# A change to a kernel

A Trainium2 kernel in raw Bass. Each change is traced through the code before it is run; then its result is given, and at the end why.

## The kernel

This version passes the check below. Parts that the changes do not touch are left out, as marked.

~~~python
from contextlib import ExitStack
import concourse.bass as bass
from concourse import mybir
F32 = mybir.dt.float32
F32R = mybir.dt.float32r
I32 = mybir.dt.int32
ACT = mybir.ActivationFunctionType
ALU = mybir.AluOpType
P = 128
LORA_SCALE = 0.5
class Tile:
    def __init__(self, pair, offset):
        self.pair, self.offset = pair, offset
        self.parity = offset % 2
    def __add__(self, n):
        return Tile(self.pair, self.offset + n)
    def __sub__(self, n):
        return Tile(self.pair, self.offset - n)
    def times(self, k, plus=0):
        return self.pair * (2 * k) + (k * self.offset + plus)
    def of_parity(self, k):
        return self.pair * k + k * (self.offset // 2 + 1)
def build(nc, x_rows, x_cols, w_gu, w_down, a_all, b_all, w_mix, idx_lora, idx_mix, out):
    TILES, _, H = x_rows.shape
    HC = H // P
    F = w_gu.shape[3]
    SAMPLES = 4
    ROWS = P // SAMPLES
    RANK = b_all.shape[1]
    SR = SAMPLES * RANK
    NS = 3
    SW = (SR + F) // NS
    starts = [max(0, SW * j - SR) for j in range(NS)]
    widths = [SW * (j + 1) - SR - starts[j] for j in range(NS)]
    assert NS * SW == SR + F and SW % 2 == 0 and SW <= 512
    FC = -(-F // P)
    chunk_rows = [min(P, F - P * k) for k in range(FC)]
    batches = [range(0, starts[1] // P), range(starts[1] // P, starts[2] // P), range(starts[2] // P, FC)]
    BATCH = max(len(b) for b in batches)
    AGU = HC * 2 * RANK
    AD = FC * RANK
    BD0 = 2 * F
    BROW = 2 * F + H
    STAGE = 2 * H
    HH = H // 2
    assert 2 * SR == P and 2 * max(widths) <= STAGE and HH + SR <= 512
    with ExitStack() as ctx:
        def sb(name, shape, dt=F32):
            return ctx.enter_context(nc.sbuf_tensor(name, shape, dt))
        def bank(name):
            return ctx.enter_context(nc.psum_tensor(name, [P, 512], F32))
        def sem(name):
            return ctx.enter_context(nc.semaphore(name))
        wgu_hi = sb("wgu_hi", [P, 2, HC, SR + F], F32R)
        wgu_lo = sb("wgu_lo", [P, 2, HC, SR + F], F32R)
        wd_hi = sb("wd_hi", [P, FC, H + SR], F32R)
        wd_lo = sb("wd_lo", [P, FC, H + SR], F32R)
        stage = sb("stage", [P, 2, STAGE])
        a_raw = sb("a_raw", [P, 2, SAMPLES, AGU + AD])
        b_raw = sb("b_raw", [P, BROW])
        b_gu = sb("b_gu", [P, 2, F], F32R)
# ... lines 62 to 68 left out
        xr = sb("xr", [P, 2, H])
        h_hi = sb("h_hi", [P, H], F32R)
        h_lo = sb("h_lo", [P, H], F32R)
        act_sb = sb("act_sb", [P, F])
# ... lines 73 to 79 left out
        tdt_lo = sb("tdt_lo", [P, P], F32R)
        own = sb("own", [P, SR])
        ident = sb("ident", [P, P])
        idx = sb("idx", [1, 2, idx_lora.shape[0]], I32)
        gu_ps = [bank(f"gu_ps{n}") for n in range(3)]
        d_banks = ctx.enter_context(nc.psum_tensor("d_banks", [P, 2, 512], F32))
        d_ps = d_banks[:, :, 0:HH]
# ... lines 87 to 89 left out
        t_bank = bank("t_bank")
        tt_ps = t_bank[:, 0:2 * P].rearrange("p (g n) -> p g n", g=2)
        tdt_ps = t_bank[:, 2 * P:3 * P]
        idx_ld = sem("idx_ld")
        w_ld = [sem(f"w_ld{n}") for n in range(3)]
        xt_ld = sem("xt_ld")
        a_ld = [sem(f"a_ld{n}") for n in range(2)]
        b_ld = [sem(f"b_ld{n}") for n in range(2)]
# ... lines 98 to 104 left out
        mix_zero = sem("mix_zero")
        w_hi_done = sem("w_hi_done")
        w_done = sem("w_done")
        xt_hi_done = sem("xt_hi_done")
        xt_done = sem("xt_done")
        agu_hi_done = sem("agu_hi_done")
        agu_done = sem("agu_done")
# ... lines 112 to 142 left out
        pieces = []
        for j in range(NS):
            for g in range(2):
                for c in range(0, HC, 2):
                    fs = slice(starts[j], starts[j] + widths[j])
                    ws = slice(SR + starts[j], SR + starts[j] + widths[j])
                    pieces.append((wgu_hi[:, g, c:c + 2, ws], wgu_lo[:, g, c:c + 2, ws],
                                   w_gu[g, c:c + 2, :, fs].rearrange("c p f -> p c f"), P, 2, widths[j]))
        GU_PIECES = len(pieces)
        for k in range(0, FC, 2):
            n = min(2, FC - k)
            r = chunk_rows[k] if n == 1 else P
            pieces.append((wd_hi[0:r, k:k + n, 0:H], wd_lo[0:r, k:k + n, 0:H],
                           w_down[k:k + n, 0:r, :].rearrange("c p f -> p c f"), r, n, H))
        def slot(n):
            _, _, _, r, c, w = pieces[n]
            flat = xr[:, :, :].rearrange("p a f -> p (a f)") if n % 3 == 2 else stage[:, n % 3, :]
            return flat[0:r, 0:c * w].rearrange("p (c f) -> p c f", c=c)
        def piece_of(g, j, c):
            return (j * 2 + g) * (HC // 2) + c // 2
        def b_half(tile):
            return (slice(0, SR), slice(SR, P)) if tile.parity == 0 else (slice(SR, P), slice(0, SR))
        def gu_cols(j):
            return slice(starts[j], starts[j] + widths[j])
        def gu_out(j, g):
            return gu_ps[(2 * j + g) % 3][:, SW - widths[j]:SW]
        def a_gu_to(w):
            return w[:, :, :, 0:SR].rearrange("p g c (s r) -> p s (g c) r", s=SAMPLES)
        def a_gu_from(tile):
            return a_raw[:, tile.parity, :, 0:AGU].rearrange("p s (n r) -> p s n r", r=RANK)
        def a_down_to(w):
            return w[:, :, H:].rearrange("p k (s r) -> p s k r", s=SAMPLES)
        def a_down_from(tile):
            return a_raw[:, tile.parity, :, AGU:].rearrange("p s (k r) -> p s k r", r=RANK)
        block = ctx.enter_context(nc.Block())
        @block.sync
        def _(sp):
            def load_xt(tile, first=False):
                at = sp.snap(tile.times(1))
                if not first:
                    sp.wait_ge(xt_done, tile.times(1))
                sp.dma_start(xt_raw[:], x_cols[bass.ds(at, 1)].rearrange("a p c n -> p (a c) n")
                             ).then_inc(xt_ld, 16)
            def load_a(tile, first=False):
                which = [sp.value_load(idx[0:1, 0, bass.ds(tile.times(SAMPLES, s), 1)], min_val=0,
                                       max_val=a_all.shape[0] - 1) for s in range(SAMPLES)]
                if not first:
                    sp.wait_ge(ad_done, tile.times(1, -1))
                for s in range(SAMPLES):
                    sp.dma_start(a_raw[:, tile.parity, s, :],
                                 a_all[bass.ds(which[s], 1)].rearrange("a p n -> (a p) n")
                                 ).then_inc(a_ld[tile.parity], 16)
            def load_b(tile, first=False):
                which = [sp.value_load(idx[0:1, 0, bass.ds(tile.times(SAMPLES, s), 1)], min_val=0,
                                       max_val=b_all.shape[0] - 1) for s in range(SAMPLES)]
                if not first:
                    sp.wait_ge(bd_done, tile.times(1, -1))
                for s in range(SAMPLES):
                    at = SR * tile.parity + RANK * s
                    sp.dma_start(b_raw[at:at + RANK, :],
                                 b_all[bass.ds(which[s], 1)].rearrange("a r n -> (a r) n")
                                 ).then_inc(b_ld[tile.parity], 16)
            def load_mix(tile, first=False):
                which = [sp.value_load(idx[0:1, 1, bass.ds(tile.times(SAMPLES, s), 1)], min_val=0,
                                       max_val=w_mix.shape[0] - 1) for s in range(SAMPLES)]
                if not first:
                    sp.wait_ge(mix_done, tile.times(1))
                for s in range(SAMPLES):
                    rs = slice(ROWS * s, ROWS * (s + 1))
                    sp.dma_start(mix_raw[rs, rs], w_mix[bass.ds(which[s], 1)].rearrange("a c d -> (a c) d")
                                 ).then_inc(mix_ld, 16)
            def load_x(tile, first=False):
                at = sp.snap(tile.times(1))
                if not first:
                    sp.wait_ge(stored[tile.parity], (tile - 2).of_parity(16))
                sp.dma_start(xr[:, tile.parity, :], x_rows[bass.ds(at, 1)].rearrange("a p h -> (a p) h")
                             ).then_inc(x_ld[tile.parity], 16)
            def store(tile):
                at = sp.snap(tile.times(1))
                sp.wait_ge(out_done, tile.times(1, 1))
                sp.dma_start(out[bass.ds(at, 1)].rearrange("a p h -> (a p) h"), xr[:, tile.parity, :]
                             ).then_inc(stored[tile.parity], 16)
            def load_piece(n):
                if n >= 3:
                    sp.wait_ge(w_done, n - 2)
                sp.dma_start(slot(n), pieces[n][2]).then_inc(w_ld[n % 3], 16)
            sp.dma_start(idx[0:1, 0, :], idx_lora.rearrange("(a n) -> a n", a=1)).then_inc(idx_ld, 16)
            sp.dma_start(idx[0:1, 1, :], idx_mix.rearrange("(a n) -> a n", a=1)).then_inc(idx_ld, 16)
            t0 = Tile(0, 0)
            load_xt(t0, first=True)
            sp.wait_ge(idx_ld, 32)
            load_a(t0, first=True)
            for n in range(0, 6):
                load_piece(n)
            load_b(t0, first=True)
            for n in range(6, 8):
                load_piece(n)
            load_xt(t0 + 1)
            load_a(t0 + 1, first=True)
            for n in range(8, 12):
                load_piece(n)
            load_b(t0 + 1, first=True)
            for n in range(12, len(pieces)):
                load_piece(n)
            sp.wait_ge(mix_zero, 1)
            load_mix(t0, first=True)
            load_xt(t0 + 2)
            sp.wait_ge(w_done, len(pieces))
            load_x(t0, first=True)
            load_a(t0 + 2)
            load_b(t0 + 2)
            def step(i, more=True, head=False):
                if more:
                    load_xt(i + 2)
                load_mix(i)
                if more:
                    load_a(i + 2)
                load_x(i, first=head)
                if more:
                    load_b(i + 2)
                store(i - 1)
# ... lines 264 to 271 left out
            for tile in (last - 1, last):
                sp.wait_ge(stored[tile.parity], tile.of_parity(16))
        @block.gpsimd
        def _(pool):
            nc.gpsimd.memset(ident[:], 0.0).then_inc(zeroed, 1)
            pool.wait_ge(zeroed, 1)
            nc.gpsimd.affine_select(out=ident[:], in_=ident[:], compare_op=ALU.not_equal, fill=1.0, base=0,
                                    pattern=[[-1, P]], channel_multiplier=1).then_inc(consts, 1)
            nc.gpsimd.memset(mix_raw[:], 0.0).then_inc(mix_zero, 1)
        @block.scalar
        def _(act):
            def hi(dst, src):
                return nc.scalar.activation(dst, src, ACT.Copy)
            def weights(n):
                act.wait_ge(w_ld[n % 3], 16 * (n // 3 + 1))
                hi(pieces[n][0], slot(n)).then_inc(w_hi_done, 1)
            def xt(tile, first=False):
                act.wait_ge(xt_ld, tile.times(16, 16))
                if not first:
                    act.wait_ge(up_mm, tile.times(NS, -NS))
                hi(xt_hi[:, tile.parity], xt_raw[:]).then_inc(xt_hi_done, 1)
            def a_gu(tile, first=False):
                act.wait_ge(a_ld[tile.parity], tile.of_parity(16 * SAMPLES))
                if not first:
                    act.wait_ge(t_mm, tile.times(1))
                hi(a_gu_to(wgu_hi), a_gu_from(tile)).then_inc(agu_hi_done, 1)
            def a_down(tile, first=False):
                act.wait_ge(a_ld[tile.parity], tile.of_parity(16 * SAMPLES))
                if not first:
                    act.wait_ge(dn_mm, tile.times(NS))
                hi(a_down_to(wd_hi), a_down_from(tile)).then_inc(ad_hi_done, 1)
            def b_slice(tile, j, first=False):
                half, _ = b_half(tile)
                act.wait_ge(b_ld[tile.parity], tile.of_parity(16 * SAMPLES))
                if not first:
                    act.wait_ge(up_mm, tile.times(NS, j + 1 - NS))
                hi(b_gu[half, :, gu_cols(j)],
                   b_raw[half, 0:2 * F].rearrange("p (g f) -> p g f", g=2)[:, :, gu_cols(j)]
                   ).then_inc(b_hi_done, 1)
            def b_down(tile, first=False):
                half, _ = b_half(tile)
                act.wait_ge(b_ld[tile.parity], tile.of_parity(16 * SAMPLES))
                if not first:
                    act.wait_ge(d_mm, tile.times(1))
                hi(b_dn[half, :], b_raw[half, BD0:]).then_inc(bd_hi_done, 1)
            def mix(tile, first=False):
                act.wait_ge(mix_ld, tile.times(16 * SAMPLES, 16 * SAMPLES))
                if not first:
                    act.wait_ge(mix_mm, tile.times(1))
                hi(mix_hi[:], mix_raw[:]).then_inc(mix_hi_done, 1)
            def silu(tile, j, first=False):
                q = tile.times(NS, j)
                act.wait_ge(gate_mm, q + 1)
                if not first:
                    act.wait_ge(at_mm, tile.times(NS, -1 if j == 0 else 0))
                nc.scalar.activation(act_sb[:, gu_cols(j)], gu_out(j, 0), ACT.Silu).then_inc(silu_done, 1)
            def act_t(tile, b, first=False):
                s = (tile.parity * NS + b) % 2
                act.wait_ge(at_mm, tile.times(NS, b + 1))
                if not (first and b < 2):
                    act.wait_ge(dn_mm, tile.times(NS, b - 1))
                n = len(batches[b])
                full = n if chunk_rows[batches[b][-1]] == P else n - 1
                last = hi(at_hi[:, s, 0:full, :], tr_ps[:, 0:full * P].rearrange("p (c n) -> p c n", n=P))
                if full < n:
                    r = chunk_rows[-1]
                    last = hi(at_hi[0:r, s, full, :], tr_ps[0:r, full * P:n * P])
                last.then_inc(at_hi_done, 1)
            def t_t(tile):
                act.wait_ge(tt_mm, tile.times(1, 1))
                hi(tt_hi[:], tt_ps).then_inc(tt_hi_done, 1)
            def td_t(tile, first=False):
                act.wait_ge(tdt_mm, tile.times(1, 1))
                if not first:
                    act.wait_ge(d_mm, tile.times(1))
                hi(tdt_hi[:], tdt_ps).then_inc(tdt_hi_done, 1)
            def h_part(tile, first=False):
                act.wait_ge(h_done, tile.times(1, 1))
                if not first:
                    act.wait_ge(mix_mm, tile.times(1))
                hi(h_hi[:], xr[:, tile.parity, :]).then_inc(h_hi_done, 1)
            def step(i, prev=True, nxt=True, head=False, second=False):
                if nxt:
                    xt(i + 1, first=head)
                if prev:
                    mix(i - 1, first=second)
                    act_t(i - 1, 2)
                t_t(i)
                if nxt:
                    a_gu(i + 1)
                silu(i, 0, first=head)
                silu(i, 1, first=head)
                if head:
                    for n in range(8, GU_PIECES):
                        weights(n)
                if nxt:
                    b_slice(i + 1, 0)
                act_t(i, 0, first=head)
                if head:
                    for n in range(GU_PIECES, GU_PIECES + 2):
                        weights(n)
                a_down(i, first=head)
                if nxt:
                    b_slice(i + 1, 1)
                if prev:
                    td_t(i - 1, first=second)
                if head:
                    for n in range(GU_PIECES + 2, GU_PIECES + 4):
                        weights(n)
                silu(i, 2, first=head)
                act_t(i, 1, first=head)
                if head:
                    for n in range(GU_PIECES + 4, len(pieces)):
                        weights(n)
                if prev:
                    h_part(i - 1, first=second)
                if nxt:
                    b_slice(i + 1, 2)
                b_down(i, first=head)
            t0 = Tile(0, 0)
            xt(t0, first=True)
            a_gu(t0, first=True)
            for n in range(0, 6):
                weights(n)
            for j in range(NS):
                b_slice(t0, j, first=True)
            for n in range(6, 8):
                weights(n)
            step(t0, prev=False, head=True)
            step(t0 + 1, second=True)
            with act.Fori(1, (TILES - 2) // 2) as pair:
                step(Tile(pair, 0))
# ... lines 404 to 412 left out
        def _(dve):
            def lo(dst, src, his):
                return nc.vector.tensor_tensor(dst, src, his.bitcast(F32), ALU.subtract)
            def weights(n):
                dve.wait_ge(w_hi_done, n + 1)
                lo(pieces[n][1], slot(n), pieces[n][0]).then_inc(w_done, 1)
            def xt(tile):
                dve.wait_ge(xt_hi_done, tile.times(1, 1))
                lo(xt_lo[:, tile.parity], xt_raw[:], xt_hi[:, tile.parity]).then_inc(xt_done, 1)
            def a_gu(tile):
                dve.wait_ge(agu_hi_done, tile.times(1, 1))
                lo(a_gu_to(wgu_lo), a_gu_from(tile), a_gu_to(wgu_hi)).then_inc(agu_done, 1)
            def a_down(tile):
                dve.wait_ge(ad_hi_done, tile.times(1, 1))
                lo(a_down_to(wd_lo), a_down_from(tile), a_down_to(wd_hi)).then_inc(ad_done, 1)
            def b_slice(tile, j):
                half, other = b_half(tile)
                dve.wait_ge(b_hi_done, tile.times(NS, j + 1))
                lo(b_gu[other, :, gu_cols(j)],
                   b_raw[half, 0:2 * F].rearrange("p (g f) -> p g f", g=2)[:, :, gu_cols(j)],
                   b_gu[half, :, gu_cols(j)]).then_inc(b_done, 1)
            def b_down(tile):
                half, other = b_half(tile)
                dve.wait_ge(bd_hi_done, tile.times(1, 1))
                lo(b_dn[other, :], b_raw[half, BD0:], b_dn[half, :]).then_inc(bd_done, 1)
            def mix(tile):
                dve.wait_ge(mix_hi_done, tile.times(1, 1))
                lo(mix_lo[:], mix_raw[:], mix_hi[:]).then_inc(mix_done, 1)
            def mul(tile, j):
                dve.wait_ge(silu_done, tile.times(NS, j + 1))
                dve.wait_ge(up_mm, tile.times(NS, j + 1))
                s = act_sb[:, gu_cols(j)]
                nc.vector.tensor_tensor(s, gu_out(j, 1), s, ALU.mult).then_inc(mul_done, 1)
            def act_t(tile, b):
                s = (tile.parity * NS + b) % 2
                dve.wait_ge(at_hi_done, tile.times(NS, b + 1))
                n = len(batches[b])
                full = n if chunk_rows[batches[b][-1]] == P else n - 1
                last = lo(at_lo[:, s, 0:full, :], tr_ps[:, 0:full * P].rearrange("p (c n) -> p c n", n=P),
                          at_hi[:, s, 0:full, :])
                if full < n:
                    r = chunk_rows[-1]
                    last = lo(at_lo[0:r, s, full, :], tr_ps[0:r, full * P:n * P], at_hi[0:r, s, full, :])
                last.then_inc(at_done, 1)
            def t_mask(tile, first=False):
                dve.wait_ge(t_mm, tile.times(1, 1))
                if not first:
                    dve.wait_ge(tt_mm, tile.times(1))
                for g in range(2):
                    for d in range(2):
                        last = nc.vector.tensor_tensor(t_own[:, g, d, :], gu_ps[g][:, 0:SR], own[:], ALU.mult)
                last.then_inc(t_done, 1)
            def td_mask(tile, first=False):
                dve.wait_ge(dn_mm, tile.times(NS, NS))
                if not first:
                    dve.wait_ge(tdt_mm, tile.times(1))
                for d in range(2):
                    last = nc.vector.tensor_tensor(td_own[:, d, :], td_ps, own[:], ALU.mult)
                last.then_inc(td_done, 1)
            def t_t(tile):
                dve.wait_ge(tt_hi_done, tile.times(1, 1))
                lo(tt_lo[:], tt_ps, tt_hi[:]).then_inc(tt_done, 1)
            def td_t(tile):
                dve.wait_ge(tdt_hi_done, tile.times(1, 1))
                lo(tdt_lo[:], tdt_ps, tdt_hi[:]).then_inc(tdt_done, 1)
            def h_sum(tile):
                dve.wait_ge(d_mm, tile.times(1, 1))
                dve.wait_ge(x_ld[tile.parity], tile.of_parity(16))
                rows = xr[:, tile.parity, :].rearrange("p (a n) -> p a n", a=2)
                nc.vector.tensor_tensor(rows, d_ps, rows, ALU.add).then_inc(h_done, 1)
            def h_part(tile):
                dve.wait_ge(h_hi_done, tile.times(1, 1))
                lo(h_lo[:], xr[:, tile.parity, :], h_hi[:]).then_inc(h_split, 1)
            def out_sum(tile):
                dve.wait_ge(mix_mm, tile.times(1, 1))
                nc.vector.tensor_tensor(xr[:, tile.parity, :], mix_ps, xr[:, tile.parity, :],
                                        ALU.add).then_inc(out_done, 1)
            def step(i, prev=True, nxt=True, head=False, second=False):
                if nxt:
                    xt(i + 1)
                if prev:
                    mix(i - 1)
                    act_t(i - 1, 2)
                t_mask(i, first=head)
                t_t(i)
                if nxt:
                    a_gu(i + 1)
                if prev:
                    td_mask(i - 1, first=second)
                mul(i, 0)
                if head:
                    for n in range(8, GU_PIECES):
                        weights(n)
                if nxt:
                    b_slice(i + 1, 0)
                mul(i, 1)
                act_t(i, 0)
                if head:
                    for n in range(GU_PIECES, GU_PIECES + 2):
                        weights(n)
                a_down(i)
                if nxt:
                    b_slice(i + 1, 1)
                if prev:
                    td_t(i - 1)
                if head:
                    for n in range(GU_PIECES + 2, GU_PIECES + 4):
                        weights(n)
                if prev:
                    h_sum(i - 1)
                act_t(i, 1)
                if head:
                    for n in range(GU_PIECES + 4, len(pieces)):
                        weights(n)
                if prev:
                    h_part(i - 1)
                mul(i, 2)
                if nxt:
                    b_slice(i + 1, 2)
                b_down(i)
                if prev:
                    out_sum(i - 1)
            nc.vector.memset(own[:], 0.0).then_inc(own_zero, 1)
            dve.wait_ge(own_zero, 1)
            for s in range(SAMPLES):
                nc.vector.memset(own[ROWS * s:ROWS * (s + 1), RANK * s:RANK * (s + 1)], LORA_SCALE
                                 ).then_inc(own_set, 1)
            dve.wait_ge(own_set, SAMPLES)
            t0 = Tile(0, 0)
            xt(t0)
            a_gu(t0)
            for n in range(0, 6):
                weights(n)
            for j in range(NS):
                b_slice(t0, j)
            for n in range(6, 8):
                weights(n)
            step(t0, prev=False, head=True)
            step(t0 + 1, second=True)
            with dve.Fori(1, (TILES - 2) // 2) as pair:
                step(Tile(pair, 0))
# ... lines 554 to 565 left out
        def _(pe):
            def t_transpose(tile, first=False):
                pe.wait_ge(t_done, tile.times(1, 1))
                if not first:
                    pe.wait_ge(tt_done, tile.times(1))
                for g in range(2):
                    last = nc.tensor.transpose(tt_ps[:, g, :], t_own[:, g].rearrange("p d n -> p (d n)"),
                                               ident[:])
                last.then_inc(tt_mm, 1)
            def dense(tile, j, g, head=False):
                if j == 0 and g == 0:
                    pe.wait_ge(xt_done, tile.times(1, 1))
                    pe.wait_ge(agu_done, tile.times(1, 1))
                if g == 0:
                    if not (head and j < 2):
                        pe.wait_ge(mul_done, tile.times(NS, j - 1))
                elif not (head and j == 0):
                    pe.wait_ge(silu_done, tile.times(NS, j))
                ps = gu_ps[(2 * j + g) % 3][:, 0:SW]
                p = tile.parity
                for c in range(HC):
                    if head and c % 2 == 0:
                        pe.wait_ge(w_done, piece_of(g, j, c) + 1)
                    w_hi, w_lo = (w[:, g, c, SW * j:SW * (j + 1)] for w in (wgu_hi, wgu_lo))
                    nc.tensor.matmul(ps, xt_hi[:, p, c, :], w_hi, start=(c == 0), stop=False)
                    nc.tensor.matmul(ps, xt_hi[:, p, c, :], w_lo, start=False, stop=False)
# ... lines 592 to 595 left out
            def adapt(tile, j, g):
                if g == 0:
                    if j == 0:
                        pe.wait_ge(tt_done, tile.times(1, 1))
                    pe.wait_ge(b_done, tile.times(NS, j + 1))
                ps = gu_out(j, g)
                nc.tensor.matmul(ps, tt_hi[:, g, :], b_gu[:, g, gu_cols(j)], start=False, stop=False,
                                 skip_group_check=(j == 0))
                nc.tensor.matmul(ps, tt_lo[:, g, :], b_gu[:, g, gu_cols(j)], start=False, stop=True,
                                 skip_group_check=(j == 0)).then_inc(up_mm if g else gate_mm, 1)
            def act_transpose(tile, b, head=False):
                pe.wait_ge(mul_done, tile.times(NS, b + 1))
                if not (head and b == 0):
                    pe.wait_ge(at_done, tile.times(NS, b))
                for n, k in enumerate(batches[b]):
                    r = chunk_rows[k]
                    last = nc.tensor.transpose(tr_ps[0:r, P * n:P * (n + 1)], act_sb[:, P * k:P * k + r],
                                               ident[:])
                last.then_inc(at_mm, 1)
            def down(tile, b, head=False):
                s = (tile.parity * NS + b) % 2
                pe.wait_ge(at_done, tile.times(NS, b + 1))
                if b == 0:
                    pe.wait_ge(ad_done, tile.times(1, 1))
                    if not head:
                        pe.wait_ge(h_done, tile.times(1))
                for n, k in enumerate(batches[b]):
                    if head:
                        pe.wait_ge(w_done, GU_PIECES + k // 2 + 1)
                    r = chunk_rows[k]
                    for t, (a, w) in enumerate(((at_hi, wd_hi), (at_hi, wd_lo), (at_lo, wd_hi))):
                        for half, cols in enumerate((slice(0, HH), slice(HH, H + SR))):
# ... lines 628 to 631 left out
            def td_transpose(tile):
                pe.wait_ge(td_done, tile.times(1, 1))
                nc.tensor.transpose(tdt_ps, td_own[:].rearrange("p d n -> p (d n)"), ident[:]
                                    ).then_inc(tdt_mm, 1)
            def adapt_down(tile):
                pe.wait_ge(tdt_done, tile.times(1, 1))
                pe.wait_ge(bd_done, tile.times(1, 1))
                for half in range(2):
                    cols = b_dn[:, HH * half:HH * (half + 1)]
                    nc.tensor.matmul(d_ps[:, half], tdt_hi[:], cols, start=False, stop=False,
                                     skip_group_check=True)
                    last = nc.tensor.matmul(d_ps[:, half], tdt_lo[:], cols, start=False, stop=True,
                                            skip_group_check=True)
                last.then_inc(d_mm, 1)
            def mix(tile, second=False):
                pe.wait_ge(mix_done, tile.times(1, 1))
                pe.wait_ge(h_split, tile.times(1, 1))
                if not second:
                    pe.wait_ge(out_done, tile.times(1))
                nc.tensor.matmul(mix_ps, mix_hi[:], h_hi[:], start=True, stop=False)
                nc.tensor.matmul(mix_ps, mix_lo[:], h_hi[:], start=False, stop=False)
                nc.tensor.matmul(mix_ps, mix_hi[:], h_lo[:], start=False, stop=True).then_inc(mix_mm, 1)
            def step(i, prev=True, head=False, second=False):
                dense(i, 0, 0, head=head)
                dense(i, 0, 1, head=head)
                if prev:
                    act_transpose(i - 1, 2)
                dense(i, 1, 0, head=head)
                t_transpose(i, first=head)
                if prev:
                    down(i - 1, 2, head=second)
                adapt(i, 0, 0)
                adapt(i, 0, 1)
                adapt(i, 1, 0)
                dense(i, 1, 1, head=head)
                adapt(i, 1, 1)
                act_transpose(i, 0, head=head)
                dense(i, 2, 0, head=head)
                if prev:
                    td_transpose(i - 1)
                dense(i, 2, 1, head=head)
                if prev:
                    adapt_down(i - 1)
                adapt(i, 2, 0)
                adapt(i, 2, 1)
                act_transpose(i, 1, head=head)
                down(i, 0, head=head)
                if prev:
                    mix(i - 1, second=second)
                down(i, 1, head=head)
# ... lines 682 to 696 left out
def kernel(**inputs):
# ... lines 698 to 700 left out
    given = {k: np.asarray(v) for k, v in inputs.items()}
# ... lines 702 to 707 left out
    def by_partition(a):
        a = np.pad(a, ((0, 0), (0, 0), (0, -a.shape[2] % P)))
        return a.reshape(a.shape[0], a.shape[1], -1, P).transpose(0, 3, 2, 1)
# ... lines 711 to 713 left out
    a_gu = np.stack([by_partition(ag), by_partition(au)], axis=2)
# ... lines 715 to 717 left out
    arrays = {
# ... lines 719 to 722 left out
        "a_all": a_all,
        "b_all": b_all,
        "w_mix": given["L1_cond_weights"],
        "idx_lora": given["itok_B_2_6"],
        "idx_mix": given["itok_B_0_15"],
    }
    arrays = {k: np.ascontiguousarray(v) for k, v in arrays.items()}
    nc = bacc.Bacc("TRN2", target_bir_lowering=False, num_devices=1, dynamic_dma_scratch_size=1024)
    args = [nc.dram_tensor(f"in_{k}", v.shape, mybir.dt.from_np(v.dtype), kind="ExternalInput").ap()
            for k, v in arrays.items()]
    out = nc.dram_tensor("out_0", (tiles, P, hidden), F32, kind="ExternalOutput").ap()
# ... lines 734 to 737 left out
~~~

## The check

Each version is built for the chip and then run in the instruction-level simulator with its race detector on. The run must end, and the outputs must be finite and agree with the reference within bounds. A version can fail by a data race, a semaphore race, a deadlock, NaN or inf, wrong values, a read of memory that it has not written, or a refusal by the build. The simulator fills memory that was never written with NaN and refuses most reads of bytes that still belong to an earlier tile.

## Change 1, to the kernel above

~~~diff
--- before.py
+++ after.py
@@ -3,7 +3,6 @@
 from concourse import mybir
 F32 = mybir.dt.float32
 F32R = mybir.dt.float32r
-I32 = mybir.dt.int32
 ACT = mybir.ActivationFunctionType
 ALU = mybir.AluOpType
 P = 128
@@ -41,9 +40,9 @@
     AD = FC * RANK
     BD0 = 2 * F
     BROW = 2 * F + H
-    STAGE = 2 * H
+    STAGE = H
     HH = H // 2
-    assert 2 * SR == P and 2 * max(widths) <= STAGE and HH + SR <= 512
+    assert 2 * SR == P and SW <= STAGE and HH + SR <= 512 and 2 * STAGE <= min(F, SAMPLES * (AGU + AD))
     with ExitStack() as ctx:
         def sb(name, shape, dt=F32):
             return ctx.enter_context(nc.sbuf_tensor(name, shape, dt))
@@ -55,7 +54,7 @@
         wgu_lo = sb("wgu_lo", [P, 2, HC, SR + F], F32R)
         wd_hi = sb("wd_hi", [P, FC, H + SR], F32R)
         wd_lo = sb("wd_lo", [P, FC, H + SR], F32R)
-        stage = sb("stage", [P, 2, STAGE])
+        stage = sb("stage", [P, 4, STAGE])
         a_raw = sb("a_raw", [P, 2, SAMPLES, AGU + AD])
         b_raw = sb("b_raw", [P, BROW])
         b_gu = sb("b_gu", [P, 2, F], F32R)
@@ -80,7 +79,6 @@
         tdt_lo = sb("tdt_lo", [P, P], F32R)
         own = sb("own", [P, SR])
         ident = sb("ident", [P, P])
-        idx = sb("idx", [1, 2, idx_lora.shape[0]], I32)
         gu_ps = [bank(f"gu_ps{n}") for n in range(3)]
         d_banks = ctx.enter_context(nc.psum_tensor("d_banks", [P, 2, 512], F32))
         d_ps = d_banks[:, :, 0:HH]
@@ -90,8 +88,7 @@
         t_bank = bank("t_bank")
         tt_ps = t_bank[:, 0:2 * P].rearrange("p (g n) -> p g n", g=2)
         tdt_ps = t_bank[:, 2 * P:3 * P]
-        idx_ld = sem("idx_ld")
-        w_ld = [sem(f"w_ld{n}") for n in range(3)]
+        w_ld = [sem(f"w_ld{n}") for n in range(10)]
         xt_ld = sem("xt_ld")
         a_ld = [sem(f"a_ld{n}") for n in range(2)]
         b_ld = [sem(f"b_ld{n}") for n in range(2)]
@@ -105,6 +102,7 @@
         mix_zero = sem("mix_zero")
         w_hi_done = sem("w_hi_done")
         w_done = sem("w_done")
+        wd_done = sem("wd_done")
         xt_hi_done = sem("xt_hi_done")
         xt_done = sem("xt_done")
         agu_hi_done = sem("agu_hi_done")
@@ -143,23 +141,35 @@
         pieces = []
         for j in range(NS):
             for g in range(2):
-                for c in range(0, HC, 2):
+                for c in range(HC):
                     fs = slice(starts[j], starts[j] + widths[j])
                     ws = slice(SR + starts[j], SR + starts[j] + widths[j])
-                    pieces.append((wgu_hi[:, g, c:c + 2, ws], wgu_lo[:, g, c:c + 2, ws],
-                                   w_gu[g, c:c + 2, :, fs].rearrange("c p f -> p c f"), P, 2, widths[j]))
+                    pieces.append((wgu_hi[:, g, c, ws], wgu_lo[:, g, c, ws], w_gu[g, c, :, fs]))
         GU_PIECES = len(pieces)
-        for k in range(0, FC, 2):
-            n = min(2, FC - k)
-            r = chunk_rows[k] if n == 1 else P
-            pieces.append((wd_hi[0:r, k:k + n, 0:H], wd_lo[0:r, k:k + n, 0:H],
-                           w_down[k:k + n, 0:r, :].rearrange("c p f -> p c f"), r, n, H))
+        for k, n in enumerate(chunk_rows):
+            pieces.append((wd_hi[0:n, k, 0:H], wd_lo[0:n, k, 0:H], w_down[k, 0:n, :]))
+        slots = [stage[:, n, :] for n in range(4)]
+        slots += [xr[:, n, :] for n in range(2)]
+        a_flat = a_raw[:, 1].rearrange("p s n -> p (s n)")
+        slots += [buf[:, STAGE * n:STAGE * (n + 1)] for buf in (a_flat, act_sb) for n in range(2)]
+        KEPT = len(slots) - 2
+        ACT_PIECES = KEPT + 2
+        def slot_no(n):
+            return n if n < KEPT + 2 else (n - KEPT - 2) % KEPT
         def slot(n):
-            _, _, _, r, c, w = pieces[n]
-            flat = xr[:, :, :].rearrange("p a f -> p (a f)") if n % 3 == 2 else stage[:, n % 3, :]
-            return flat[0:r, 0:c * w].rearrange("p (c f) -> p c f", c=c)
+            to = pieces[n][0]
+            return slots[slot_no(n)][0:to.shape[0], 0:to.shape[1]]
+        def slot_before(n):
+            return None if n < KEPT + 2 else n - KEPT - (2 if n < 2 * KEPT + 2 else 0)
+        def slot_uses(n):
+            return sum(slot_no(m) == slot_no(n) for m in range(n + 1))
+        def piece_split(eng, n):
+            if n < GU_PIECES:
+                eng.wait_ge(w_done, n + 1)
+            else:
+                eng.wait_ge(wd_done, n - GU_PIECES + 1)
         def piece_of(g, j, c):
-            return (j * 2 + g) * (HC // 2) + c // 2
+            return (j * 2 + g) * HC + c
         def b_half(tile):
             return (slice(0, SR), slice(SR, P)) if tile.parity == 0 else (slice(SR, P), slice(0, SR))
         def gu_cols(j):
@@ -184,7 +194,7 @@
                 sp.dma_start(xt_raw[:], x_cols[bass.ds(at, 1)].rearrange("a p c n -> p (a c) n")
                              ).then_inc(xt_ld, 16)
             def load_a(tile, first=False):
-                which = [sp.value_load(idx[0:1, 0, bass.ds(tile.times(SAMPLES, s), 1)], min_val=0,
+                which = [sp.value_load(idx_lora[0:1, bass.ds(tile.times(SAMPLES, s), 1)], min_val=0,
                                        max_val=a_all.shape[0] - 1) for s in range(SAMPLES)]
                 if not first:
                     sp.wait_ge(ad_done, tile.times(1, -1))
@@ -193,7 +203,7 @@
                                  a_all[bass.ds(which[s], 1)].rearrange("a p n -> (a p) n")
                                  ).then_inc(a_ld[tile.parity], 16)
             def load_b(tile, first=False):
-                which = [sp.value_load(idx[0:1, 0, bass.ds(tile.times(SAMPLES, s), 1)], min_val=0,
+                which = [sp.value_load(idx_lora[0:1, bass.ds(tile.times(SAMPLES, s), 1)], min_val=0,
                                        max_val=b_all.shape[0] - 1) for s in range(SAMPLES)]
                 if not first:
                     sp.wait_ge(bd_done, tile.times(1, -1))
@@ -203,7 +213,7 @@
                                  b_all[bass.ds(which[s], 1)].rearrange("a r n -> (a r) n")
                                  ).then_inc(b_ld[tile.parity], 16)
             def load_mix(tile, first=False):
-                which = [sp.value_load(idx[0:1, 1, bass.ds(tile.times(SAMPLES, s), 1)], min_val=0,
+                which = [sp.value_load(idx_mix[0:1, bass.ds(tile.times(SAMPLES, s), 1)], min_val=0,
                                        max_val=w_mix.shape[0] - 1) for s in range(SAMPLES)]
                 if not first:
                     sp.wait_ge(mix_done, tile.times(1))
@@ -223,32 +233,29 @@
                 sp.dma_start(out[bass.ds(at, 1)].rearrange("a p h -> (a p) h"), xr[:, tile.parity, :]
                              ).then_inc(stored[tile.parity], 16)
             def load_piece(n):
-                if n >= 3:
-                    sp.wait_ge(w_done, n - 2)
-                sp.dma_start(slot(n), pieces[n][2]).then_inc(w_ld[n % 3], 16)
-            sp.dma_start(idx[0:1, 0, :], idx_lora.rearrange("(a n) -> a n", a=1)).then_inc(idx_ld, 16)
-            sp.dma_start(idx[0:1, 1, :], idx_mix.rearrange("(a n) -> a n", a=1)).then_inc(idx_ld, 16)
+                if slot_before(n) is not None:
+                    piece_split(sp, slot_before(n))
+                sp.dma_start(slot(n), pieces[n][2]).then_inc(w_ld[slot_no(n)], 16)
             t0 = Tile(0, 0)
             load_xt(t0, first=True)
-            sp.wait_ge(idx_ld, 32)
+            for n in range(0, 4):
+                load_piece(n)
             load_a(t0, first=True)
-            for n in range(0, 6):
+            for n in range(4, 12):
                 load_piece(n)
             load_b(t0, first=True)
-            for n in range(6, 8):
+            for n in range(12, GU_PIECES):
                 load_piece(n)
             load_xt(t0 + 1)
+            for n in range(GU_PIECES, len(pieces)):
+                load_piece(n)
+            piece_split(sp, len(pieces) - 1)
             load_a(t0 + 1, first=True)
-            for n in range(8, 12):
-                load_piece(n)
             load_b(t0 + 1, first=True)
-            for n in range(12, len(pieces)):
-                load_piece(n)
             sp.wait_ge(mix_zero, 1)
             load_mix(t0, first=True)
+            load_x(t0, first=True)
             load_xt(t0 + 2)
-            sp.wait_ge(w_done, len(pieces))
-            load_x(t0, first=True)
             load_a(t0 + 2)
             load_b(t0 + 2)
             def step(i, more=True, head=False):
@@ -278,12 +285,16 @@
             nc.gpsimd.affine_select(out=ident[:], in_=ident[:], compare_op=ALU.not_equal, fill=1.0, base=0,
                                     pattern=[[-1, P]], channel_multiplier=1).then_inc(consts, 1)
             nc.gpsimd.memset(mix_raw[:], 0.0).then_inc(mix_zero, 1)
+            for n in range(GU_PIECES, len(pieces)):
+                pool.wait_ge(w_hi_done, n + 1)
+                nc.gpsimd.tensor_tensor(pieces[n][1], slot(n), pieces[n][0].bitcast(F32), ALU.subtract
+                                        ).then_inc(wd_done, 1)
         @block.scalar
         def _(act):
             def hi(dst, src):
                 return nc.scalar.activation(dst, src, ACT.Copy)
             def weights(n):
-                act.wait_ge(w_ld[n % 3], 16 * (n // 3 + 1))
+                act.wait_ge(w_ld[slot_no(n)], 16 * slot_uses(n))
                 hi(pieces[n][0], slot(n)).then_inc(w_hi_done, 1)
             def xt(tile, first=False):
                 act.wait_ge(xt_ld, tile.times(16, 16))
@@ -322,7 +333,9 @@
             def silu(tile, j, first=False):
                 q = tile.times(NS, j)
                 act.wait_ge(gate_mm, q + 1)
-                if not first:
+                if first:
+                    act.wait_ge(w_done, ACT_PIECES)
+                else:
                     act.wait_ge(at_mm, tile.times(NS, -1 if j == 0 else 0))
                 nc.scalar.activation(act_sb[:, gu_cols(j)], gu_out(j, 0), ACT.Silu).then_inc(silu_done, 1)
             def act_t(tile, b, first=False):
@@ -350,54 +363,63 @@
                 if not first:
                     act.wait_ge(mix_mm, tile.times(1))
                 hi(h_hi[:], xr[:, tile.parity, :]).then_inc(h_hi_done, 1)
-            def step(i, prev=True, nxt=True, head=False, second=False):
-                if nxt:
-                    xt(i + 1, first=head)
-                if prev:
-                    mix(i - 1, first=second)
-                    act_t(i - 1, 2)
+            def first_step(i):
+                xt(i, first=True)
+                for n in range(0, 4):
+                    weights(n)
+                a_gu(i, first=True)
+                for n in range(4, 12):
+                    weights(n)
                 t_t(i)
+                b_slice(i, 0, first=True)
+                b_slice(i, 1, first=True)
+                for n in range(12, 16):
+                    weights(n)
+                silu(i, 0, first=True)
+                silu(i, 1, first=True)
+                for n in range(16, 20):
+                    weights(n)
+                act_t(i, 0, first=True)
+                a_down(i, first=True)
+                for n in range(20, GU_PIECES):
+                    weights(n)
+                b_slice(i, 2, first=True)
+                xt(i + 1, first=True)
+                for n in range(GU_PIECES, GU_PIECES + 6):
+                    weights(n)
+                silu(i, 2, first=True)
+                act_t(i, 1, first=True)
+                for n in range(GU_PIECES + 6, len(pieces)):
+                    weights(n)
+                a_gu(i + 1)
+                for j in range(NS):
+                    b_slice(i + 1, j)
+                b_down(i, first=True)
+            def step(i, nxt=True, second=False):
+                if nxt:
+                    xt(i + 1)
+                mix(i - 1, first=second)
+                act_t(i - 1, 2)
+                t_t(i)
                 if nxt:
                     a_gu(i + 1)
-                silu(i, 0, first=head)
-                silu(i, 1, first=head)
-                if head:
-                    for n in range(8, GU_PIECES):
-                        weights(n)
+                silu(i, 0)
+                silu(i, 1)
                 if nxt:
                     b_slice(i + 1, 0)
-                act_t(i, 0, first=head)
-                if head:
-                    for n in range(GU_PIECES, GU_PIECES + 2):
-                        weights(n)
-                a_down(i, first=head)
+                act_t(i, 0)
+                a_down(i)
                 if nxt:
                     b_slice(i + 1, 1)
-                if prev:
-                    td_t(i - 1, first=second)
-                if head:
-                    for n in range(GU_PIECES + 2, GU_PIECES + 4):
-                        weights(n)
-                silu(i, 2, first=head)
-                act_t(i, 1, first=head)
-                if head:
-                    for n in range(GU_PIECES + 4, len(pieces)):
-                        weights(n)
-                if prev:
-                    h_part(i - 1, first=second)
+                td_t(i - 1, first=second)
+                silu(i, 2)
+                act_t(i, 1)
+                h_part(i - 1, first=second)
                 if nxt:
                     b_slice(i + 1, 2)
-                b_down(i, first=head)
+                b_down(i)
             t0 = Tile(0, 0)
-            xt(t0, first=True)
-            a_gu(t0, first=True)
-            for n in range(0, 6):
-                weights(n)
-            for j in range(NS):
-                b_slice(t0, j, first=True)
-            for n in range(6, 8):
-                weights(n)
-            step(t0, prev=False, head=True)
+            first_step(t0)
             step(t0 + 1, second=True)
             with act.Fori(1, (TILES - 2) // 2) as pair:
                 step(Tile(pair, 0))
@@ -487,51 +509,62 @@
                 dve.wait_ge(mix_mm, tile.times(1, 1))
                 nc.vector.tensor_tensor(xr[:, tile.parity, :], mix_ps, xr[:, tile.parity, :],
                                         ALU.add).then_inc(out_done, 1)
-            def step(i, prev=True, nxt=True, head=False, second=False):
+            def first_step(i):
+                xt(i)
+                for n in range(0, 4):
+                    weights(n)
+                a_gu(i)
+                for n in range(4, 12):
+                    weights(n)
+                t_mask(i, first=True)
+                t_t(i)
+                b_slice(i, 0)
+                b_slice(i, 1)
+                for n in range(12, 16):
+                    weights(n)
+                mul(i, 0)
+                for n in range(16, 20):
+                    weights(n)
+                mul(i, 1)
+                act_t(i, 0)
+                a_down(i)
+                for n in range(20, GU_PIECES):
+                    weights(n)
+                b_slice(i, 2)
+                xt(i + 1)
+                act_t(i, 1)
+                mul(i, 2)
+                a_gu(i + 1)
+                for j in range(NS):
+                    b_slice(i + 1, j)
+                b_down(i)
+            def step(i, nxt=True, second=False):
                 if nxt:
                     xt(i + 1)
-                if prev:
-                    mix(i - 1)
-                    act_t(i - 1, 2)
-                t_mask(i, first=head)
+                mix(i - 1)
+                act_t(i - 1, 2)
+                t_mask(i)
                 t_t(i)
                 if nxt:
                     a_gu(i + 1)
-                if prev:
-                    td_mask(i - 1, first=second)
+                td_mask(i - 1, first=second)
                 mul(i, 0)
-                if head:
-                    for n in range(8, GU_PIECES):
-                        weights(n)
                 if nxt:
                     b_slice(i + 1, 0)
                 mul(i, 1)
                 act_t(i, 0)
-                if head:
-                    for n in range(GU_PIECES, GU_PIECES + 2):
-                        weights(n)
                 a_down(i)
                 if nxt:
                     b_slice(i + 1, 1)
-                if prev:
-                    td_t(i - 1)
-                if head:
-                    for n in range(GU_PIECES + 2, GU_PIECES + 4):
-                        weights(n)
-                if prev:
-                    h_sum(i - 1)
+                td_t(i - 1)
+                h_sum(i - 1)
                 act_t(i, 1)
-                if head:
-                    for n in range(GU_PIECES + 4, len(pieces)):
-                        weights(n)
-                if prev:
-                    h_part(i - 1)
+                h_part(i - 1)
                 mul(i, 2)
                 if nxt:
                     b_slice(i + 1, 2)
                 b_down(i)
-                if prev:
-                    out_sum(i - 1)
+                out_sum(i - 1)
             nc.vector.memset(own[:], 0.0).then_inc(own_zero, 1)
             dve.wait_ge(own_zero, 1)
             for s in range(SAMPLES):
@@ -539,15 +572,7 @@
                                  ).then_inc(own_set, 1)
             dve.wait_ge(own_set, SAMPLES)
             t0 = Tile(0, 0)
-            xt(t0)
-            a_gu(t0)
-            for n in range(0, 6):
-                weights(n)
-            for j in range(NS):
-                b_slice(t0, j)
-            for n in range(6, 8):
-                weights(n)
-            step(t0, prev=False, head=True)
+            first_step(t0)
             step(t0 + 1, second=True)
             with dve.Fori(1, (TILES - 2) // 2) as pair:
                 step(Tile(pair, 0))
@@ -584,8 +609,8 @@
                 ps = gu_ps[(2 * j + g) % 3][:, 0:SW]
                 p = tile.parity
                 for c in range(HC):
-                    if head and c % 2 == 0:
-                        pe.wait_ge(w_done, piece_of(g, j, c) + 1)
+                    if head:
+                        piece_split(pe, piece_of(g, j, c))
                     w_hi, w_lo = (w[:, g, c, SW * j:SW * (j + 1)] for w in (wgu_hi, wgu_lo))
                     nc.tensor.matmul(ps, xt_hi[:, p, c, :], w_hi, start=(c == 0), stop=False)
                     nc.tensor.matmul(ps, xt_hi[:, p, c, :], w_lo, start=False, stop=False)
@@ -621,7 +646,7 @@
                         pe.wait_ge(h_done, tile.times(1))
                 for n, k in enumerate(batches[b]):
                     if head:
-                        pe.wait_ge(w_done, GU_PIECES + k // 2 + 1)
+                        piece_split(pe, GU_PIECES + k)
                     r = chunk_rows[k]
                     for t, (a, w) in enumerate(((at_hi, wd_hi), (at_hi, wd_lo), (at_lo, wd_hi))):
                         for half, cols in enumerate((slice(0, HH), slice(HH, H + SR))):
@@ -723,8 +748,8 @@
         "a_all": a_all,
         "b_all": b_all,
         "w_mix": given["L1_cond_weights"],
-        "idx_lora": given["itok_B_2_6"],
-        "idx_mix": given["itok_B_0_15"],
+        "idx_lora": given["itok_B_2_6"][None],
+        "idx_mix": given["itok_B_0_15"][None],
     }
     arrays = {k: np.ascontiguousarray(v) for k, v in arrays.items()}
     nc = bacc.Bacc("TRN2", target_bir_lowering=False, num_devices=1, dynamic_dma_scratch_size=1024)
~~~

### Trace

1. The hunks in order.
- `I32`, the SBUF tensor `idx` and `idx_ld` go. The index arrays gain a leading axis of 1, and `value_load` reads them from DRAM.
- `STAGE` becomes H, and `stage` becomes four slots instead of two double-width ones.
- `w_ld` grows to 10 semaphores, and `wd_done` is new.
- Pieces become single chunks in ten slots: `stage` 0-3, `xr` 4-5, `a_raw[:, 1]` 6-7, `act_sb` 8-9. New helpers are `slot_no`, `slot_before`, `slot_uses` and `piece_split`; `piece_of` changes.
- The SP prologue is reordered.
- Pool computes the low parts of the down pieces.
- The first `silu` waits on `w_done`.
- ACT and DVE gain `first_step`, and their `step` loses `prev` and `head`.
- PE waits through `piece_split`.

2. Sizes. SR=64 and RANK=16. The loop bounds 20 and `GU_PIECES` suit HC=4, so H=512 and GU_PIECES=24. F is not printed; F=1376 fits every assert and serves as the trial value. It gives SW=480, starts 0/416/896, widths 416/480/480, FC=11, a last chunk of 96 rows and 35 pieces. `SAMPLES*(AGU+AD)` = 4*(128+176) = 1216, at least 1024. `stage` stays at 2048 floats per partition and `idx` goes, so space does not grow.

3. Slot arithmetic, with KEPT=8. Pieces 0..9 use slots 0..9. Piece 10 gives slot 0, with `slot_before` = 10-8-2 = 0. Piece 17 gives slot 7, before 7. Piece 18 gives slot 0, before 10. Piece 24 gives slot 6, before 16. Piece 34 gives slot 0, before 26. Each predecessor is the true last user. `slot_uses(18)` is 3 (pieces 0, 10, 18), so ACT waits for 48 on `w_ld[0]`. The third load is issued only after piece 10 was split, so no slot semaphore has two DMAs in flight. The skill page "DMA: Bandwidth & Descriptors" warns about exactly that sharing, and it does not arise.

4. Does the split wait cover both readers of a slot? DVE's `weights` waits `w_hi_done >= n+1` before its subtract, and Pool does the same. `w_done` is incremented only by DVE for 0..23 and `wd_done` only by Pool for 24..34, both in order. Piece 31 waits w_done 24; piece 32 waits wd_done 1. Both the high read and the low read are therefore finished.

5. Borrowed memory handed to its real owner.
- `a_raw[:, 1]`: the last users are pieces 32 and 33. `piece_split(sp, len(pieces) - 1)` waits wd_done 11 before `load_a(t0 + 1, first=True)`. Tile 0 uses parity 0 only.
- `xr`: the last users are 30 and 31. `load_x(t0)` follows the same wait, and parity 1 is loaded later still.
- `act_sb`: pieces 8 and 9 only. `act.wait_ge(w_done, ACT_PIECES)` waits for 10, so DVE's reads are over before the first Silu writes.

6. PE order in the head. dense(0,0), dense(0,1) and dense(1,0) need pieces 0..11. `piece_of(1,0,0)` = 4 and `piece_of(0,1,3)` = 11 match the append order. ACT and DVE split 0..11 before their `t_t` and `t_mask`. SP issues pieces 10 and 11 after w_done 1 and 2. Nothing circular shows. The `t_mm` increment is probably among the omitted lines of `dense`, which the diff does not touch.

7. Next, adapt(0,0), (0,1) and (1,0) need b_done 1 and 2, which ACT and DVE give right after `t_t`. Then come pieces 12..15, which dense(1,1) needs together with silu_done 1. SP's waits for 12..15 are w_done 3..6. silu 0 needs gate_mm 1 and silu 1 needs gate_mm 2, both issued before dense(1,1). DVE's mul 0 needs up_mm 1. Pieces 16..19 precede mul 1 on DVE, and SP's waits for them are w_done 7, 8, 11, 12. dense(2,0) needs mul_done 1 and those pieces.

8. Could piece 20..23 and dense(2,1) stall? SP waits w_done 13..16 for them. DVE's mul 1 needs up_mm 2, given by adapt(1,1). act_t(0) needs the transpose after mul_done 1. a_down needs only the early A load. Pieces 20..23 and b_slice 2 then release adapt(2,*).

9. The end of the first step. SP's `load_xt(t0 + 1)` waits xt_done 1. ACT's pieces 24..29 need w_done 17..22, all given before DVE's act_t(0,1). silu 2 needs gate_mm 3. act_t(0,1) needs at_mm 2, issued after mul_done 2 and at_done 1. Pieces 30..34 need w_done 23 and 24 and wd_done 1..3; Pool's subtracts have no wait besides `w_hi_done`. After wd_done 11, a_gu(t0+1) waits a_ld[1] at 64 and t_mm 1. PE's down(0,0) and down(0,1) wait wd_done up to 7 and at_done up to 2, so that chain ends too.

10. Moved B slices. For t0+1, the ACT waits are `up_mm` >= 1, 2, 3, covering tile 0's adapt reads of each column range. b_hi_done counts run 1..6 in tile order, matching DVE's `times(NS, j + 1)`. b_down(t0) comes after them on both engines; it needs neither, and SP's `load_b(t0 + 2)` waits bd_done 1 only after issuing B for t0+1.

11. The second step. ACT's xt(t0+2) waits xt_ld 48 and up_mm 3. SP issues that load after xt_done 2, already reached. PE's dense waits xt_done 2, agu_done 2 and mul_done 2. ACT's act_t(0,2) waits dn_mm 1. The new bodies repeat the old order with `prev` true, so PSUM access order in `t_bank`, `tr_ps` and the `gu_ps` banks stays. The tail callers (partly left out) cannot be checked for a `prev=` argument.

12. The Pool subtract. Its operands are `slot(n)`, `wd_hi` bitcast to F32, and `wd_lo`, all in SBUF, so the ban on PSUM for GpSimd is respected. Its shared port with VectorE costs time only. No Pool subtract reads another's output, so the warning about cores drifting apart has nothing to act on. The A columns `H:` written by ACT and DVE are disjoint from `0:H`. The Trainium skill does not say whether a Pool write in F32R is rounded as VectorE's is; the difference is small and this is a residual risk.

13. Index loads. `idx_lora[0:1, bass.ds(...)]` is a one-element read of an input nobody writes, so dropping `idx_ld` loses no order. The old DMA into an I32 tile ran on SP, which cannot cast, so the dtype was already int32. A register load from DRAM with a dynamic offset has a small chance of a build refusal. Shapes agree elsewhere: `w_down[k, 0:n, :]` is [n, 512], equal to the slot slice.

14. Weighing. No race or cycle is found. The residual doubts are the DRAM `value_load` and the F32R output on Pool. The riskiest new access is A of tile 1 landing in `a_raw[:, 1]` over pieces 32 and 33, closed by `piece_split(sp, len(pieces) - 1)`. The forecast is a pass.

Verdict before the run: it passes the check (chance of passing: 85 in 100).

### Result

The version passed the check.

## Why change 1 passed

A near version deadlocked:

~~~text
DeadlockException: Deadlock detected!
simulate(): machine quiescent with 25 timeline(s) still parked — deadlock:
  core 0 I-1564: parked on SemWait { wait: SyncWait { sync_type: semaphore, id: 125, ant_name: Some("w_hi_done"), wait_mode: sem_ge_imm, wait_value: Some(25), wait_reg: None }, receive_overhead_ns: 35 }
  core 0 I-1631: parked on SemWait { wait: SyncWait { sync_type: semaphore, id: 140, ant_name: Some("gate_mm"), wait_mode: sem_ge_imm, wait_value: Some(2), wait_reg: None }, receive_overhead_ns: 4 }
[cut]
~~~

From that version to this one:

~~~diff
--- before.py
+++ after.py
@@ -373,9 +373,9 @@
                 t_t(i)
                 b_slice(i, 0, first=True)
+                b_slice(i, 1, first=True)
                 for n in range(12, 16):
                     weights(n)
                 silu(i, 0, first=True)
                 silu(i, 1, first=True)
-                b_slice(i, 1, first=True)
                 for n in range(16, 20):
                     weights(n)
@@ -520,8 +520,8 @@
                 t_t(i)
                 b_slice(i, 0)
+                b_slice(i, 1)
                 for n in range(12, 16):
                     weights(n)
                 mul(i, 0)
-                b_slice(i, 1)
                 for n in range(16, 20):
                     weights(n)
~~~

The first step could most easily have broken at the second B slice. PE issues `adapt(i, 1, 0)` before `dense(i, 1, 1)`. That adapt waits `pe.wait_ge(b_done, tile.times(NS, j + 1))`, here `b_done` >= 2, and only then raises `gate_mm` to 2. On ACT, `silu(i, 1, first=True)` waits `gate_mm` >= 2. ACT must therefore issue `b_slice(i, 1, first=True)` before that silu, because DVE's low half, which raises `b_done`, waits for ACT's `b_hi_done`.

In the near version the slice stood after both silus on ACT. ACT parked on `gate_mm` 2, as the message prints. The slice behind it never ran, so DVE could not bring `b_done` to 2 and PE stayed in `adapt(i, 1, 0)`. The other printed wait, `w_hi_done` 25, is Pool's first one, `pool.wait_ge(w_hi_done, n + 1)` with n = 24; it is a consequence, since ACT never reached piece 24. The remaining parked lines are cut, so the PE and DVE parts come from the code.

By the code, DVE's later slice alone closes no cycle: `mul(i, 0)` needs only `silu_done` 1 and `up_mm` 1, both reachable with `b_done` 1. That variant was not run. The deciding rule is in the code: each engine's waits are met in program order, so a producer must not stand behind a wait that needs it.

The trace in hindsight. The forecast was right. Step 7 decided it: adapt(0,0), (0,1) and (1,0) "need b_done 1 and 2, which ACT and DVE give right after `t_t`", and silu 1 needs `gate_mm` 2. It did not spell out that moving the slice past silu 1 would close a cycle. Steps 3 to 5 recount correctly, and `w_hi_done` 25 supports GU_PIECES = 24. The result settles for the build and simulator that `value_load` from a DRAM input is accepted, that Pool's F32R output stays within bounds, and that the tail callers match the new `step`. It settles nothing about F32R rounding on the chip. Step 2's F = 1376 was a trial value; step 6 took the `t_mm` increment, and step 11 the tail callers, from left-out lines.

To carry over. When a prologue is reordered across in-order engines, follow each wait to its producer and check that the producer's own instruction does not stand behind that wait on the same engine, as `b_slice(i, 1)` did behind `silu(i, 1)`.
